# A change to a kernel

A Trainium2 kernel in raw Bass. Each change is traced through the code before it is run; then its result is given, and at the end why.

## The inputs

From the reference program:

~~~python
kernel_name = 'mk_seq_postln_d1_jaxref_r8_22b81a'
_drawn_inputs = setup_inputs
def setup_inputs(seed: int=0):
    np.random.seed(seed)
    _w = jnp.asarray
    def _L0_attn_setup():
        import jax, jax.numpy as jnp
        import numpy as np
        DIM = 512
        N_HEADS = 32
        N_KV_HEADS = 8
        HEAD_DIM = DIM // N_HEADS
        N_REP = N_HEADS // N_KV_HEADS
        ROPE_BASE = 500000.0
        B, S = (2, 256)
        def _rope_cos_sin(seq_len, head_dim):
            inv_freq = 1.0 / ROPE_BASE ** (jnp.arange(0, head_dim, 2, dtype=jnp.float32) / head_dim)
            t = jnp.arange(seq_len, dtype=jnp.float32)
            freqs = jnp.outer(t, inv_freq)
            return (jnp.cos(freqs), jnp.sin(freqs))
        def _apply_rope(x, cos, sin):
            half = x.shape[-1] // 2
            x1, x2 = (x[..., :half], x[..., half:])
            return jnp.concatenate([x1 * cos - x2 * sin, x2 * cos + x1 * sin], axis=-1)
        key = jax.random.key(seed)
        k1, k2, k3 = jax.random.split(key, 3)
        x = jax.random.normal(k1, (B, S, DIM), dtype=jnp.float32)
        qkv_out = (N_HEADS + 2 * N_KV_HEADS) * HEAD_DIM
        w_qkv = jax.random.normal(k2, (qkv_out, DIM), dtype=jnp.float32) * DIM ** (-0.5)
        w_o = jax.random.normal(k3, (DIM, DIM), dtype=jnp.float32) * DIM ** (-0.5)
        return {'x': x, 'w_qkv': w_qkv, 'w_o': w_o}
    _L0_attn_in = _L0_attn_setup()
    def _L0_ffn_setup():
        import jax, jax.numpy as jnp
        import numpy as np
        B, S, D, O, E, R = (4, 256, 512, 512, 8, 16)
        SCALING = 32.0 / 16.0
        MAX_THRESHOLD = 0.125
        key = jax.random.key(seed)
        ks = jax.random.split(key, 8)
        return {'x': jax.random.normal(ks[0], (B, S, D), jnp.float32), 'W_base': jax.random.normal(ks[1], (O, D), jnp.float32) * (1.0 / np.sqrt(D)), 'b_base': jax.random.normal(ks[2], (O,), jnp.float32) * 0.02, 'W_gate': jax.random.normal(ks[3], (E, D), jnp.float32) * (1.0 / np.sqrt(D)), 'W_thr': jax.random.normal(ks[4], (D,), jnp.float32) * (1.0 / np.sqrt(D)), 'b_thr': jax.random.normal(ks[5], (1,), jnp.float32) * 0.02, 'A_w': jax.random.normal(ks[6], (E, R, D), jnp.float32) * (1.0 / np.sqrt(D)), 'B_w': jax.random.normal(ks[7], (E, O, R), jnp.float32) * (1.0 / np.sqrt(R))}
    _L0_ffn_in = _L0_ffn_setup()
    _d = {'L0_attn_x': _L0_attn_in['x'], 'L0_attn_w_qkv': _L0_attn_in['w_qkv'], 'L0_attn_w_o': _L0_attn_in['w_o'], 'L0_ffn_W_base': _L0_ffn_in['W_base'], 'L0_ffn_b_base': _L0_ffn_in['b_base'], 'L0_ffn_W_gate': _L0_ffn_in['W_gate'], 'L0_ffn_W_thr': _L0_ffn_in['W_thr'], 'L0_ffn_b_thr': _L0_ffn_in['b_thr'], 'L0_ffn_A_w': _L0_ffn_in['A_w'], 'L0_ffn_B_w': _L0_ffn_in['B_w']}
    _x0 = _d['L0_attn_x']
    _d['L0_attn_x'] = jax.random.normal(jax.random.fold_in(jax.random.key(seed), 1), (4, 256, 512), dtype=_x0.dtype)
    del _x0
    return _d
def setup_inputs(seed=0):
    import zlib
    import numpy as np
    out = dict(_drawn_inputs(seed))
    spreads = {}
    factors = {'L0_ffn_b_base': 5.53}
    for name, (base, spread) in spreads.items():
        noise = np.random.default_rng([zlib.crc32(name.encode()), seed]).standard_normal(out[name].shape)
        drawn = base * np.exp(spread * noise) if base else spread * noise
        out[name] = jnp.asarray(drawn.astype(out[name].dtype))
    for name, factor in factors.items():
        out[name] = (out[name] * factor).astype(out[name].dtype)
    return out
~~~

## The kernel

This version passes the check below. Parts that the changes do not touch are left out, as marked.

~~~python
from contextlib import ExitStack
import math
import concourse.bass as bass
from concourse import mybir
F32 = mybir.dt.float32
F32R = mybir.dt.float32r
BF16 = mybir.dt.bfloat16
F16 = mybir.dt.float16
ALU = mybir.AluOpType
ACT = mybir.ActivationFunctionType
AX = mybir.AxisListType
P = 128
B, S, D = 4, 256, 512
NT = S // P
KC = D // P
G, R, DH = 8, 4, 16
H = G * R
QK = (R + 1) * P
QKV = QK + G * DH
E, LR = 8, 16
AG = E * LR + E + 2
EPS = 1e-5
SCALING = 2.0
MAX_THRESHOLD = 0.125
SCALE = 1.0 / math.sqrt(DH)
Q_PARTS = (0, 1, 0, 1, 2, 0)
K_PARTS = (0, 0, 1, 1, 0, 2)
ROWS = 16 * len(Q_PARTS)
PAIRS = G // 2
QUAD = 2 * DH
UNITS = B * G
PCOLS = R * S + R * P
MASKED = -1e37
WARM_UP = 56
WAIT_WARM = 12
PROBS = 3
GROUP = 2
GROUPS = G // GROUP
V_RING = 3
LAG_ST, LAG_PV = 4, 5
STEPS = UNITS + LAG_PV
PLAN = {
# ... lines 43 to 53 left out
HEAD = (("qkv", 1, 0), ("qkv", 1, 1))
EVACUATED = {0: HEAD[1:]}
SPLIT_STEP = {(1, 0): 0, (1, 1): 1, (1, 2): 2, (2, 0): 6, (2, 1): 7, (2, 2): 7, (3, 0): 14, (3, 1): 15, (3, 2): 18}
FILL_STEP = {1: 3, 2: 11, 3: 20}
CHUNK_STEP = (2, 3, 4, 5, 6, 7, 8, 9, 10, 12)
X_HIGH_STEP, X_LOW_STEP = 3, 6
KINDS = {"q": "qkv", "w": "wo", "y": "yT", "a": "adapt", "f": "ffn", "h": "hT"}
X_TOK_STEP = (11, 17, 25, 33)
def build(nc, xT, x, wqkv, wo, wb, ag, bw, bbase, bthr, tab, out):
    ctx = ExitStack()
    with ctx:
        def sb(name, shape, dt):
            return ctx.enter_context(nc.sbuf_tensor(name, shape, dt))
        def sem(name):
            return ctx.enter_context(nc.semaphore(name))
        raw = sb("raw", [P, 3 * QKV], F32)
        s_buf, y_buf = (raw[:, i * NT * D:(i + 1) * NT * D].rearrange("p (t d) -> p t d", t=NT) for i in range(2))
        h_w = raw[:, 2 * NT * D:2 * NT * D + NT * E * LR].rearrange("p (t n) -> p t n", t=NT)
# ... lines 72 to 101 left out
        mean_var = sb("mean_var", [P, NT, 2], F32)
        var_eps = sb("var_eps", [P, NT], F32)
        rstd = sb("rstd", [P, NT], F32)
# ... lines 105 to 115 left out
        late_hT = [spare_hi[:, 2 * KC * S + i * S:2 * KC * S + (i + 1) * S].rearrange("p (t q) -> p t q", t=NT)
                   for i in range(2)]
        ident = sb("ident", [P, P], F32)
# ... lines 119 to 123 left out
        half = sb("half", [P, NT], F32)
        score = [ctx.enter_context(nc.psum_tensor(f"score{i}", [P, 512], F32)) for i in range(2)]
        st = [ctx.enter_context(nc.psum_tensor(f"st{i}", [P, 512], F32)) for i in range(2)]
        o_ps = ctx.enter_context(nc.psum_tensor("o_ps", [P, 512], F32))
        accs = [ctx.enter_context(nc.psum_tensor(f"acc{i}", [P, 512], F32)) for i in range(2)]
        turn_ps = ctx.enter_context(nc.psum_tensor("turn", [P, 512], F32))
        raw_in = [sem(f"raw_in{i}") for i in range(3)]
        raw_hi = sem("raw_hi")
        raw_lo = sem("raw_lo")
        first_in = [sem(f"first_in{i}") for i in range(4)]
        xT_in, x_in, small_in, tab_in = sem("xT_in"), sem("x_in"), sem("small_in"), sem("tab_in")
        xT_hi_done, xT_lo_done = sem("xT_hi_done"), sem("xT_lo_done")
        consts, ones = sem("consts"), sem("ones")
        acc_full, acc_free, h_copied = sem("acc_full"), sem("acc_free"), sem("h_copied")
        turn_full, turn_free = sem("turn_full"), sem("turn_free")
        swap_done, rope_done, rest_done = sem("swap_done"), sem("rope_done"), sem("rest_done")
        v_step = sem("v_step")
        k_full, rest_first = sem("k_full"), sem("rest_first")
        part_done = [sem(f"part_done{i}") for i in range(3)]
        aug_in = [sem(f"aug_in{i}") for i in range(2)]
        max_in = [sem(f"max_in{i}") for i in range(2)]
        score_full, score_free = sem("score_full"), sem("score_free")
        st_full, exp_done, masked = sem("st_full"), sem("exp_done"), sem("masked")
        pv_done, o_read, attn_done, attn_hi, attn_lo = sem("pv_done"), sem("o_read"), sem("attn_done"), sem("attn_hi"), sem("attn_lo")
        turn_hi = sem("turn_hi")
        stat_done, rstd_done, ln_done, yb_done = sem("stat_done"), sem("rstd_done"), sem("ln_done"), sem("yb_done")
        gate_act, gate_dve, hw_done = sem("gate_act"), sem("gate_dve"), sem("hw_done")
        dve_chain, pool_chain = sem("dve_chain"), sem("pool_chain")
        stored = [sem(f"stored{i}") for i in range(NT)]
        def s_of(b):
            return late_s if b % 2 else s_buf
        def y_of(b):
            return late_y if b % 2 else y_buf
        def yT_of(b):
            return late_yT if b % 2 else (yT_hi, yT_lo)
        def hT_of(b):
            return late_hT if b % 2 else (hT_hi, hT_lo)
        LN, EVAC = ("wo", "ffn"), ("qkv", "wo", "ffn")
        ACC, TURN = ("qkv", "wo", "adapt", "ffn"), ("max", "yT", "hT")
        def pieces(j, late):
            found = []
            for word in PLAN.get(j, "|").split("|")[late].split():
                name, _, q = word.partition(".")
                found.append(((KINDS[name[0]], int(name[1]), int(name[2])), int(q) if q else None))
            return found
        def turns(j, late):
            now = [task for task, q in pieces(j, late) if q is None]
            if not late and j % GROUP == 0 and 0 < j <= UNITS:
                now.insert(0, ("max", (j - 1) // G, (j // GROUP - 1) % GROUPS))
            return now
        def dense_of(j):
            return [task for late in (False, True) for task, q in pieces(j, late) if q == 3]
        def evacuated(j):
            return [*EVACUATED.get(j, ()), *dense_of(j - 1)]
# ... lines 178 to 180 left out
        def nth(task, kinds):
            return sum(t[0] in kinds for t in order[:order.index(task)])
# ... lines 183 to 191 left out
        def bank(task):
            return banks[task]
        def value_bank(b):
            return bank(("qkv", b, 2)) if b else st[1]
        def last_user(task):
            users = [t for t in begun if banks[t] is banks[task]]
            i = users.index(task)
            return users[i - 1] if i else None
# ... lines 200 to 208 left out
        def held(n):
            if n < first_chunks:
                place = (raw[:, 0:2 * S], raw[:, 2 * S:4 * S], raw[:, 4 * S:8 * S], x_tok[:, :, :].rearrange("p t d -> p (t d)"))[n]
                return place.rearrange("p (k n) -> p k n", n=S)
            return raw[:, slot(n) * QKV:slot(n) * QKV + chunks[n][1]]
        def slot(n):
            return (n - first_chunks) % 3
        def landed(n):
            return first_in[n] if n < first_chunks else raw_in[slot(n)]
        def arrived(n):
            return 16 if n < first_chunks else 16 * ((n - first_chunks) // 3 + 1)
        def turned_pair(n):
            if n == 0 or n > 2:
                return swapped[:, :], roped_cos[:, :]
            return prob[:, n - 1, 0:2 * S], prob[:, n - 1, 2 * S:4 * S]
        chunk_step = {n: CHUNK_STEP[n - first_chunks] for n in range(first_chunks, len(chunks))}
        def copies(b):
            return 2 * len(Q_PARTS) * (b // 2 + 1) + (Q_PARTS.count(0) if b % 2 == 0 else 0)
        block = ctx.enter_context(nc.Block())
        @block.sync
        def _(sp):
            def load_chunk(n):
                if n >= first_chunks:
                    sp.wait_ge(raw_lo, max(n - 2, first_chunks))
                sp.dma_start(held(n), chunks[n][0]).then_inc(landed(n), 16)
            def load_xT(b):
                if b:
                    sp.wait_ge(xT_lo_done, b)
                sp.dma_start(xT_raw[:, :, :], xT[b]).then_inc(xT_in, 16)
            def fill_aug(b, kinds):
                i = b % 2
                if b >= 2:
                    sp.wait_ge(st_full, 3 * G * (b - 1))
                for n in kinds:
                    sp.wait_ge(part_done[n], 3 * (b + 1))
                    for s in range(len(Q_PARTS)):
                        if Q_PARTS[s] == n:
# ... lines 246 to 250 left out
            def fill_first(tasks, kinds):
                heads = slice(2 * tasks[0], 2 * tasks[-1] + 2)
                for n in kinds:
                    sp.wait_ge(part_done[n], 3 if n == 2 else tasks[-1] + 1)
                    for s in range(len(Q_PARTS)):
                        if Q_PARTS[s] == n:
                            q = q_aug[0][s:ROWS:len(Q_PARTS), :, :].rearrange("p (g r) t -> p g r t", r=R)
                            sp.dma_start(q[:, :, heads, :], part[n][:, heads, :]).then_inc(aug_in[0], 16)
            def fill_max(b, k):
                n = GROUPS * b + k
                sp.wait_ge(turn_free, nth(("max", b, k), TURN) + 1)
                for c in range(2):
                    sp.dma_start(q_aug[b % 2][ROWS + c:ROWS + c + 1, GROUP * R * k:GROUP * R * (k + 1), :],
                                 m_part[c][:, :]).then_inc(max_in[n % 2], 16)
            load_xT(0)
            for n in range(first_chunks):
                load_chunk(n)
            sp.dma_start(tables[:, :, :], tab).then_inc(tab_in, 16)
            load_xT(1)
            sp.dma_start(b_row[:, :], bbase).then_inc(small_in, 16)
            sp.dma_start(b_thr[:, :], bthr).then_inc(small_in, 16)
            fill_first((0,), (0,))
            load_xT(2)
            fill_first((1,), (0,))
            fill_first((0, 1), (1,))
            fill_first((0, 1), (2,))
            sp.dma_start(k_aug[0][K_PARTS.index(2):ROWS:len(K_PARTS), :, :], part[2][:, R, :]).then_inc(aug_in[0], 16)
            def store(b, t):
                sp.wait_ge(ln_done, nth(("ffn", b, t), LN) + 1)
                sp.dma_start(out[b][:, t, :], s_of(b)[:, t, :]).then_inc(stored[t], 16)
            for j in range(STEPS):
                for n in chunk_step:
                    if chunk_step[n] == j + 1:
                        load_chunk(n)
                if j == 0:
                    load_xT(3)
                for b in range(B):
                    if j == X_TOK_STEP[b]:
                        if b:
                            sp.wait_ge(acc_free, nth(("wo", b - 1, 1), EVAC) + 1)
                        sp.dma_start(x_tok[:, :, :], x[b]).then_inc(x_in, 16)
                for kind, b, t in turns(j, False):
                    if kind == "max":
                        fill_max(b, t)
                for b in range(1, B):
                    if j == FILL_STEP[b]:
                        fill_aug(b, (0,))
                    if j == FILL_STEP[b] + 1:
                        fill_aug(b, (1, 2))
                for kind, b, t in dense_of(j - 2):
                    if kind == "ffn":
                        store(b, t)
            for kind, b, t in dense_of(STEPS - 1) + dense_of(STEPS):
                if kind == "ffn":
                    store(b, t)
            for t in range(NT):
                sp.wait_ge(stored[t], 16 * B)
        @block.tensor
        def _(pe):
            def take(task, kinds, full, free):
                n = nth(task, kinds)
                if n:
                    pe.wait_ge(free, n)
            def three(dst, a_hi, a_lo, b_hi, b_lo, first, last):
                pe.matmul(dst, a_hi, b_hi, start=first, stop=False)
                pe.matmul(dst, a_hi, b_lo, start=False, stop=False)
                return pe.matmul(dst, a_lo, b_hi, start=False, stop=last)
            def bank_free(task):
                owner = last_user(task)
                if owner is None:
                    if task in tail:
                        pe.wait_ge(score_free, 3 * UNITS)
                elif owner[0] == "adapt":
                    pe.wait_ge(h_copied, owner[1] + 1)
                else:
                    pe.wait_ge(acc_free, nth(owner, EVAC) + 1)
            def dense_quarter(task, q):
                kind, b, t = task
# ... lines 329 to 355 left out
                elif kind == "adapt":
                    tt = q // 2
                    pe.wait_ge(turn_free, nth(("yT", b, tt), TURN) + 1)
                    for k in (2 * (q % 2), 2 * (q % 2) + 1):
                        if b == 0 and q == 0:
# ... lines 361 to 363 left out
                else:
# ... lines 365 to 372 left out
                    else:
                        if q == 0:
                            pe.wait_ge(turn_free, nth(("yT", b, t), TURN) + 1)
                        last = three(acc[:, :], yT_of(b)[0][:, t, q, :], yT_of(b)[1][:, t, q, :], wb_hi[:, q, :], wb_lo[:, q, :],
                                     q == 0, False)
                    if kind == "ffn" and q == KC - 1 and b < B - 1:
                        pe.wait_ge(turn_free, nth(("hT", b, t), TURN) + 1)
                        last = three(acc[:, :], hT_of(b)[0][:, t, :], hT_of(b)[1][:, t, :], bw_hi[:, :], bw_lo[:, :], False, True)
                if q == 3 and not (kind == "ffn" and b == B - 1):
                    last.then_inc(acc_full, 1)
            def adapters(t):
                pe.wait_ge(turn_free, nth(("hT", B - 1, t), TURN) + 1)
                three(bank(("ffn", B - 1, t))[:, :], late_hT[0][:, t, :], late_hT[1][:, t, :], bw_hi[:, :], bw_lo[:, :],
                      False, True).then_inc(acc_full, 1)
# ... lines 387 to 440 left out
                        last = pe.matmul(o_ps[QUAD * r:QUAD * (r + 1), odd * S + kb * P:(odd + 1) * S],
                                         v_one[:, b % V_RING, kb, g, :], (late if kb else early)[:, r, :],
                                         start=(not odd and kb == 0), stop=True, skip_group_check=True)
                last.then_inc(pv_done, 1)
            def max_turn(b, k):
                take(("max", b, k), TURN, turn_full, turn_free)
                pe.wait_ge(score_free, 3 * GROUP * (GROUPS * b + k + 1))
                pe.transpose(turn_ps[0:NT * GROUP * R, 0:P], neg_max[:, (GROUPS * b + k) % 2, :, :].rearrange("p h t -> p (h t)"),
                             ident[:, :]).then_inc(turn_full, 1)
            def turn_rows(task, src, ready, count):
                take(task, TURN, turn_full, turn_free)
                pe.wait_ge(ready, count)
                for k in range(KC):
                    last = pe.transpose(turn_ps[:, k * P:(k + 1) * P], src[:, k * P:(k + 1) * P], ident[:, :])
                last.then_inc(turn_full, 1)
            def turn(task):
                kind, b, t = task
                if kind == "max":
                    max_turn(b, t)
                if kind == "yT":
                    turn_rows(task, y_of(b)[:, t, :], ln_done, nth(("wo", b, t), LN) + 1)
                if kind == "hT":
                    take(task, TURN, turn_full, turn_free)
                    pe.wait_ge(hw_done, b + 1)
                    pe.transpose(turn_ps[:, 0:P], h_w[:, t, :], ident[:, :]).then_inc(turn_full, 1)
            def dense(j, late):
                for task, q in pieces(j, late):
                    if q is None:
                        turn(task)
                    else:
                        dense_quarter(task, q)
            pe.wait_ge(consts, 2)
            for _ in range(WARM_UP):
                pe.matmul(score[0][:, 0:P], ident_b[:, :], ident_b[:, :], start=True, stop=True)
            for i in range(3):
                for q in range(4):
                    dense_quarter(("qkv", 0, i), q)
            for task in HEAD:
                for q in range(4):
                    dense_quarter(task, q)
            for q in range(2):
                dense_quarter(("qkv", 1, 2), q)
            for _ in range(WAIT_WARM):
                pe.matmul(score[1][:, 0:P], ident_b[:, :], ident_b[:, :], start=True, stop=True)
            for j in range(STEPS):
                first, second, third = j < UNITS, 0 <= j - LAG_ST < UNITS, 0 <= j - LAG_PV < UNITS
                if second:
# ... lines 488 to 507 left out
        def _(act):
            def high(n):
                act.wait_ge(landed(n), arrived(n))
                _, _, hi, _, scale = chunks[n]
                act.activation(hi, held(n), ACT.Copy, scale=scale).then_inc(raw_hi, 1)
            def x_high(b):
                act.wait_ge(xT_in, 16 * (b + 1))
                if b == 2:
                    act.wait_ge(acc_full, nth(("qkv", 0, 2), ACC) + 1)
                act.activation(x_home[b][0], xT_raw[:, :, :], ACT.Copy).then_inc(xT_hi_done, 1)
            def value_copy(b):
                acc = value_bank(b)
                act.wait_ge(acc_full, nth(("qkv", b, 2), ACC) + 1)
                if b >= V_RING:
                    act.wait_ge(pv_done, G * (b - V_RING + 1))
                if b == 0:
                    act.wait_ge(consts, 5)
                act.activation(v_one[:, b % V_RING, :, :, 0:DH].rearrange("p t g d -> p (t g) d"),
                               acc[:, S:2 * S].rearrange("p (n d) -> p n d", d=DH), ACT.Copy).then_inc(v_step, 1)
            def qkv(b, i):
                acc = bank(("qkv", b, i))
# ... lines 529 to 536 left out
                swapped = turned_pair(n)[0]
                act.activation(swapped[0:64, 0:w], acc[64:128, 0:w], ACT.Copy).then_inc(swap_done, 1)
                act.activation(swapped[64:128, 0:w], acc[0:64, 0:w], ACT.Copy).then_inc(swap_done, 1)
                if i == 2 and b:
                    value_copy(b)
            def exps(u, n):
                i = u % PROBS
                if u >= PROBS and n == 0:
                    act.wait_ge(pv_done, u - PROBS + 1)
                use = 3 * u + n
                act.wait_ge(st_full, use + 1)
                act.activation(prob[:, i, n * 512:(n + 1) * 512], st[use % 2][:, :], ACT.Exp, scale=SCALE).then_inc(exp_done, 1)
            def attn_high(n):
                b, pair = divmod(n, PAIRS)
                act.wait_ge(attn_done, n + 1)
                if n == PAIRS:
                    act.wait_ge(acc_full, nth(("qkv", 1, 2), ACC) + 1)
                if b >= 2 and pair == 0:
                    act.wait_ge(acc_full, nth(("wo", b - 2, NT - 1), ACC) + 1)
                act.activation(aT_hi[:, b % 2, pair, :], attn[:, n % 2, :], ACT.Copy).then_inc(attn_hi, 1)
            def turned(task):
                kind, b, t = task
                act.wait_ge(turn_full, nth(task, TURN) + 1)
                if b == 0:
                    act.wait_ge(acc_full, nth(("qkv", 3, 2), ACC) + 1)
                if b >= 2:
                    act.wait_ge(acc_full, nth(("ffn", b - 2, t), ACC) + 1)
                act.activation(yT_of(b)[0][:, t, :, :].rearrange("p k q -> p (k q)"), turn_ps[:, :], ACT.Copy).then_inc(turn_hi, 1)
            def h_turned(task):
                kind, b, t = task
                act.wait_ge(turn_full, nth(task, TURN) + 1)
                if b >= 2:
                    act.wait_ge(acc_full, nth(("ffn", b - 2, t), ACC) + 1)
                act.activation(hT_of(b)[0][:, t, :], turn_ps[:, 0:P], ACT.Copy).then_inc(turn_hi, 1)
            def adapt(task):
                kind, b, t = task
                act.wait_ge(acc_full, nth(task, ACC) + 1)
                if b:
                    act.wait_ge(hw_done, b)
                act.activation(h_raw[:, :, :], bank(task)[:, :].rearrange("p (t n) -> p t n", t=NT)[:, :, 0:AG],
                               ACT.Copy).then_inc(h_copied, 1)
            def normalize(n, src, dst, t):
                act.wait_ge(rstd_done, n + 1)
                act.activation(dst, src, ACT.Identity, bias=shift[:, t:t + 1],
                               scale=rstd[:, t:t + 1]).then_inc(ln_done, 1)
            def turn(task):
                if task[0] == "yT":
                    turned(task)
                if task[0] == "hT":
                    h_turned(task)
            def gate(b):
                act.wait_ge(gate_dve, b + 1)
                if b == 0:
                    act.wait_ge(consts, 4)
                for t in range(NT):
                    act.activation(gate_e[:, t, :], h_raw[:, t, E * LR:E * LR + E], ACT.Exp, bias=neg_top[:, t:t + 1],
                                   accum_out=gate_c[:, 0, t:t + 1]).then_inc(gate_act, 1)
                act.activation(gate_c[:, 1, :], h_raw[:, :, AG - 2], ACT.Exp, scale=-1.0,
                               bias=b_thr[:, 0:1]).then_inc(gate_act, 1)
            def tiles_of(i):
                return slice(2 * i, min(2 * i + 2, R + 1))
            def split_first(b, i):
                act.wait_ge(rope_done, 3 * b + i + 1)
                if b:
                    act.wait_ge(aug_in[(b - 1) % 2], 16 * copies(b - 1))
                act.activation(part[0][:, tiles_of(i), :], qk[:, tiles_of(i), :], ACT.Copy).then_inc(part_done[0], 1)
            def split_second(b, i):
                if b == 0 and i == 0:
                    act.wait_ge(rest_first, 1)
                else:
                    act.wait_ge(rest_done, 3 * b + i)
                act.activation(part[1][:, tiles_of(i), :], qk[:, tiles_of(i), :], ACT.Copy).then_inc(part_done[1], 1)
            x_high(0)
            for n in range(first_chunks):
# ... lines 611 to 614 left out
            split_first(0, 0)
            qkv(0, 2)
            split_first(0, 1)
            split_second(0, 0)
            split_first(0, 2)
            split_second(0, 1)
            split_second(0, 2)
            for n in (0, 1):
                act.wait_ge(part_done[n], 3)
                for s in range(len(K_PARTS)):
                    if K_PARTS[s] == n:
                        act.dma_start(k_aug[0][s:ROWS:len(K_PARTS), :, :], part[n][:, R, :]).then_inc(aug_in[0], 16)
            qkv(1, 0)
            value_copy(0)
            x_high(2)
            def layer_norm(task):
                kind, b, t = task
                if kind == "wo":
                    normalize(nth(task, LN), s_of(b)[:, t, :], y_of(b)[:, t, :], t)
                if kind == "ffn":
                    normalize(nth(task, LN), y_of(b)[:, t, :], s_of(b)[:, t, :], t)
            for j in range(STEPS):
                second = 0 <= j - LAG_ST < UNITS
                if second:
                    exps(j - LAG_ST, 0)
                    exps(j - LAG_ST, 1)
                for task in dense_of(j - 2):
                    layer_norm(task)
                if second:
                    exps(j - LAG_ST, 2)
                for task in turns(j, False):
                    turn(task)
                for kind, b, t in evacuated(j):
                    if kind == "qkv":
                        qkv(b, t)
                    if kind == "adapt":
                        adapt((kind, b, t))
                if j < STEPS - 1 and 0 <= j - LAG_PV - 1 and (j - LAG_PV - 1) % 2:
                    attn_high((j - LAG_PV - 1) // 2)
                for b in range(1, B):
                    for i in range(3):
                        if SPLIT_STEP[b, i] == j - 1:
                            split_second(b, i)
                for b in range(1, B):
                    for i in range(3):
                        if SPLIT_STEP[b, i] == j:
                            split_first(b, i)
                for kind, b, t in dense_of(j - 1):
                    if kind == "adapt":
                        gate(b)
                if j == STEPS - 1:
                    attn_high((j - LAG_PV) // 2)
                for n in chunk_step:
                    if chunk_step[n] == j:
                        high(n)
                if j == X_HIGH_STEP:
                    x_high(3)
            b = B - 1
            turn(("hT", b - 1, 0))
            layer_norm(("wo", b, 0))
            turn(("yT", b, 0))
            turn(("hT", b - 1, 1))
            layer_norm(("wo", b, 1))
            turn(("yT", b, 1))
            layer_norm(("ffn", b - 1, 0))
            adapt(("adapt", b, 0))
            gate(b)
            turn(("hT", b, 0))
            turn(("hT", b, 1))
            layer_norm(("ffn", b - 1, 1))
            layer_norm(("ffn", b, 0))
            layer_norm(("ffn", b, 1))
        @block.vector
        def _(dve):
            links = [0]
            def link(ins):
                links[0] += 1
                ins.then_inc(dve_chain, 1)
                dve.wait_ge(dve_chain, links[0])
            def low(n):
                dve.wait_ge(raw_hi, n + 1)
                _, _, hi, lo, scale = chunks[n]
                dve.scalar_tensor_tensor(lo, held(n), scale, hi.bitcast(F32), ALU.mult,
                                         ALU.subtract).then_inc(raw_lo, 1)
            def x_low(b):
                dve.wait_ge(xT_hi_done, b + 1)
                dve.tensor_tensor(x_home[b][1], xT_raw[:, :, :], x_home[b][0].bitcast(F32),
                                  ALU.subtract).then_inc(xT_lo_done, 1)
            def qkv(b, i):
                n = 3 * b + i
                acc = bank(("qkv", b, i))
                if n == 2:
                    dve.wait_ge(k_full, 1)
# ... lines 708 to 722 left out
            def maximum(u, i):
                b, g = divmod(u, G)
                n = u // GROUP
                if u % GROUP == 0 and i == 0 and n >= 2:
                    dve.wait_ge(turn_full, nth(("max", (n - 2) // GROUPS, (n - 2) % GROUPS), TURN) + 1)
                t, first, heads = ((0, 0, 4), (1, 0, 2), (1, 2, 2))[i]
                use = 3 * u + i
# ... lines 730 to 734 left out
            def max_parts(b, k):
                n = GROUPS * b + k
                dve.wait_ge(turn_full, nth(("max", b, k), TURN) + 1)
                if n:
                    dve.wait_ge(max_in[(n - 1) % 2], 32 * ((n - 1) // 2 + 1))
                src = turn_ps[0:NT * GROUP * R, 0:P]
                link(dve.tensor_copy(m_part[0][:, :], src))
                dve.tensor_tensor(m_part[1][:, :], src, m_part[0][:, :], ALU.subtract).then_inc(turn_free, 1)
            def normalize(n):
                dve.wait_ge(pv_done, 2 * n + 2)
                dve.transpose(o_turn[:, :, :, :].rearrange("p o k c -> p (o k c)"), o_ps[:, :]).then_inc(o_read, 1)
                dve.wait_ge(o_read, n + 1)
                link(dve.reciprocal(o_inv[:, :, :], o_turn[:, :, :, DH]))
                o_norm = o_turn[:, 0, :, :]
                link(dve.tensor_tensor(o_norm.rearrange("p k (o d) -> p k o d", o=2), o_turn[:, :, :, 0:DH].rearrange("p o k d -> p k o d"),
                                       o_inv[:, :, :].rearrange("p o k -> p k o").unsqueeze(3).broadcast_to(
                                           [P, S // QUAD, 2, DH]), ALU.mult))
                if n >= 2:
                    dve.wait_ge(attn_lo, n - 1)
                dve.transpose(attn[:, n % 2, :], o_norm.rearrange("p k c -> p (k c)")).then_inc(attn_done, 1)
            def turned(task):
                kind, b, t = task
                dve.wait_ge(turn_hi, nth(task, ("yT", "hT")) + 1)
                if kind == "hT":
                    hi, lo, src = hT_of(b)[0][:, t, :], hT_of(b)[1][:, t, :], turn_ps[:, 0:P]
                else:
                    hi, lo = (x_[:, t, :, :].rearrange("p k q -> p (k q)") for x_ in yT_of(b))
                    src = turn_ps[:, :]
                dve.tensor_tensor(lo, src, hi.bitcast(F32), ALU.subtract).then_inc(turn_free, 1)
            def residual(task):
                kind, b, t = task
                dve.wait_ge(acc_full, nth(task, ACC) + 1)
                if nth(task, LN) >= 2:
                    dve.wait_ge(ln_done, nth(task, LN) - 1)
                if kind == "wo":
                    dve.wait_ge(x_in, 16 * (b + 1))
                    if b >= 2:
                        dve.wait_ge(stored[t], 16 * (b - 1))
                    res, dst = x_tok[:, t, :], s_of(b)[:, t, :]
                else:
                    dve.wait_ge(yb_done, NT * b + t + 1)
                    res, dst = s_of(b)[:, t, :], y_of(b)[:, t, :]
                dve.tensor_tensor(dst, bank(task)[:, :], res, ALU.add).then_inc(acc_free, 1)
            def moments(task):
                kind, b, t = task
                dve.wait_ge(acc_free, nth(task, EVAC) + 1)
                link(dve.bn_stats(stats[:, t, :], (s_of(b) if kind == "wo" else y_of(b))[:, t, :]))
                dve.bn_aggr(mean_var[:, t, :], stats[:, t, :]).then_inc(stat_done, 1)
            def chained(ins):
                links[0] += 1
                ins.then_inc(dve_chain, 1)
            def after_chained():
                dve.wait_ge(dve_chain, links[0])
            wide = [P, NT, E]
            def gate_top(b):
                dve.wait_ge(h_copied, b + 1)
                dve.tensor_reduce(neg_top[:, :], h_raw[:, :, E * LR:E * LR + E], AX.X, ALU.max,
                                  negate=True).then_inc(gate_dve, 1)
            def gate_one(b):
                dve.wait_ge(gate_act, 3 * (b + 1))
                chained(dve.tensor_scalar(gate_c[:, 1, :], gate_c[:, 1, :], 1.0, None, ALU.add))
            def gate_inverse(b):
                after_chained()
                link(dve.reciprocal(gate_r[:, :, :], gate_c[:, :, :]))
                dve.tensor_scalar(gate_t[:, :], gate_r[:, 1, :], MAX_THRESHOLD, None, ALU.mult)
                chained(dve.tensor_tensor(gate_w[:, :, :], gate_e[:, :, :],
                                          gate_r[:, 0, :].unsqueeze(2).broadcast_to(wide), ALU.mult))
            def gate_threshold(b):
                after_chained()
                link(dve.tensor_tensor(gate_w[:, :, :], gate_w[:, :, :],
                                       gate_t[:, :].unsqueeze(2).broadcast_to(wide), ALU.subtract))
                chained(dve.tensor_scalar(gate_w[:, :, :], gate_w[:, :, :], 0.0, None, ALU.max))
            def gate_sum(b):
                after_chained()
                link(dve.tensor_reduce(w_sum[:, :], gate_w[:, :, :], AX.X, ALU.add))
                chained(dve.scalar_tensor_tensor(w_sum[:, :], w_sum[:, :], 0.0, w_sum[:, :], ALU.is_equal, ALU.add))
            def gate_weights(b):
                after_chained()
                link(dve.reciprocal(w_inv[:, :], w_sum[:, :]))
                link(dve.tensor_tensor(gate_w[:, :, :], gate_w[:, :, :],
                                       w_inv[:, :].unsqueeze(2).broadcast_to(wide), ALU.mult))
                if b:
                    dve.wait_ge(turn_full, nth(("hT", b - 1, NT - 1), TURN) + 1)
                for t in range(NT):
                    ins = dve.tensor_tensor(h_w[:, t, :].rearrange("p (e r) -> p e r", e=E),
                                            h_raw[:, t, 0:E * LR].rearrange("p (e r) -> p e r", e=E),
                                            gate_w[:, t, :].unsqueeze(2).broadcast_to([P, E, LR]), ALU.mult)
                ins.then_inc(hw_done, 1)
            def turn(task):
                if task[0] == "max":
                    max_parts(task[1], task[2])
                else:
                    turned(task)
            def rotate(i):
                tiles = 2 if i < 2 else 1
                sin = tables[:, 1:2, :].broadcast_to([P, tiles, S])
                swapped = turned_pair(i)[0]
                swap = swapped[:, 0:tiles * S].rearrange("p (i t) -> p i t", i=tiles)
                chained(dve.tensor_tensor(swap, swap, sin, ALU.mult))
            def rotate_add(i):
                tiles = 2 if i < 2 else 1
                swapped, roped_cos = turned_pair(i)
                after_chained()
                dve.tensor_tensor(qk[:, 2 * i:2 * i + tiles, :].rearrange("p i t -> p (i t)"), roped_cos[:, 0:tiles * S],
                                  swapped[:, 0:tiles * S], ALU.add).then_inc(rope_done, 1)
            def split_first(i):
                c = slice(2 * i, min(2 * i + 2, R + 1))
                dve.wait_ge(part_done[0], i + 1)
                dve.tensor_tensor(qk[:, c, :], qk[:, c, :], part[0][:, c, :], ALU.subtract).then_inc(rest_done, 1)
            def split_second(i):
                c = slice(2 * i, min(2 * i + 2, R + 1))
                dve.wait_ge(part_done[1], i + 1)
                dve.wait_ge(rest_done, i)
                dve.tensor_tensor(part[2][:, c, :], qk[:, c, :], part[1][:, c, :], ALU.subtract).then_inc(part_done[2], 1)
            for i in range(2):
                dve.memset(k_aug[i][ROWS:ROWS + 2, :, :], 1.0).then_inc(ones, 1)
            x_low(0)
            for n in range(first_chunks):
                low(n)
            qkv(0, 0)
            rotate(0)
            rotate_add(0)
            qkv(0, 1)
            rotate(1)
            rotate_add(1)
            qkv(0, 2)
            rotate(2)
            rotate_add(2)
            split_first(1)
            split_first(2)
            split_second(1)
            split_second(2)
            qkv(1, 0)
            def statistics(task):
                residual(task)
                moments(task)
            for j in range(STEPS):
                first = j < UNITS
                gates = [b for kind, b, t in dense_of(j - 1) if kind == "adapt"]
                if first:
                    maximum(j, 0)
                    maximum(j, 1)
                for task in turns(j, False):
                    if task[0] == "max":
                        turn(task)
                if j >= UNITS and (j - LAG_PV) % 2 and j < STEPS - 1:
                    normalize((j - LAG_PV) // 2)
                for b in gates:
                    gate_top(b)
                for task in dense_of(j - 1):
                    if task[0] in LN:
                        statistics(task)
                for task in turns(j, False):
                    if task[0] == "hT":
                        turn(task)
                if first:
                    maximum(j, 2)
                for task in turns(j, False):
# ... lines 893 to 907 left out
                    normalize((j - LAG_PV) // 2)
                for kind, b, t in dense_of(j - 2):
                    if kind == "adapt":
                        gate_sum(b)
                        gate_weights(b)
            b = B - 1
            gate_sum(b - 1)
            gate_weights(b - 1)
            statistics(("wo", b, 0))
            turn(("hT", b - 1, 0))
            statistics(("wo", b, 1))
            turn(("yT", b, 0))
            turn(("hT", b - 1, 1))
            turn(("yT", b, 1))
            statistics(("ffn", b - 1, 0))
            gate_top(b)
            gate_one(b)
            gate_inverse(b)
            gate_threshold(b)
            gate_sum(b)
            gate_weights(b)
            residual(("ffn", b - 1, 1))
            turn(("hT", b, 0))
            turn(("hT", b, 1))
            moments(("ffn", b - 1, 1))
            statistics(("ffn", b, 0))
            statistics(("ffn", b, 1))
        @block.gpsimd
        def _(pool):
            links = [0]
            def link(ins):
                links[0] += 1
                ins.then_inc(pool_chain, 1)
                pool.wait_ge(pool_chain, links[0])
            link(pool.memset(ident[:, :], 1.0))
            link(pool.memset(mask_b[:, :], 0.0))
            link(pool.memset(ident_b[:, :], 1.0))
            diagonal = dict(compare_op=ALU.is_equal, fill=0.0, base=0, pattern=[[-1, P]], channel_multiplier=1)
            pool.affine_select(out=ident[:, :], in_=ident[:, :], **diagonal).then_inc(consts, 1)
            pool.affine_select(out=ident_b[:, :], in_=ident_b[:, :], **diagonal).then_inc(consts, 1)
            pool.affine_select(out=mask_b[:, :], in_=mask_b[:, :], compare_op=ALU.is_ge, fill=MASKED, base=0,
                               pattern=[[-1, P]], channel_multiplier=1).then_inc(consts, 1)
            pool.memset(half[:, :], -0.5)
            pool.memset(v_one[:, :, :, :, :], 1.0).then_inc(consts, 1)
            pool.wait_ge(small_in, 32)
            pool.tensor_scalar(b_thr[:, :], b_thr[:, :], -1.0, 0.0, ALU.mult, ALU.add).then_inc(consts, 1)
            def qkv(b, i):
                n = 3 * b + i
                tiles = 2 if i < 2 else 1
# ... lines 957 to 964 left out
                pool.tensor_tensor(qk[:, 2 * i:2 * i + tiles, :].rearrange("p i t -> p (i t)"), roped_cos[:, 0:w],
                                   swapped[:, 0:w], ALU.add).then_inc(rope_done, 1)
            def split_first(b, i):
                c = slice(2 * i, min(2 * i + 2, R + 1))
                pool.wait_ge(part_done[0], 3 * b + i + 1)
                pool.tensor_tensor(qk[:, c, :], qk[:, c, :], part[0][:, c, :],
                                   ALU.subtract).then_inc(rest_done if b else rest_first, 1)
            def x_low(b):
                pool.wait_ge(xT_hi_done, b + 1)
                pool.tensor_tensor(x_home[b][1], xT_raw[:, :, :], x_home[b][0].bitcast(F32),
                                   ALU.subtract).then_inc(xT_lo_done, 1)
            def split_second(b, i):
                c = slice(2 * i, min(2 * i + 2, R + 1))
                pool.wait_ge(part_done[1], 3 * b + i + 1)
                if b == 0:
                    pool.wait_ge(rest_first, 1)
                else:
                    pool.wait_ge(rest_done, 3 * b + i)
                pool.tensor_tensor(part[2][:, c, :], qk[:, c, :], part[1][:, c, :], ALU.subtract).then_inc(part_done[2], 1)
            def mask(u):
                i = u % PROBS
                for c, width in ((0, S), (R * S, P)):
                    pool.wait_ge(exp_done, 3 * u + (3 if c else 2))
                    v = prob[:, i, c:c + R * width].rearrange("p (r q) -> p r q", r=R)[:, :, 0:P]
                    pool.affine_select(out=v, in_=v, compare_op=ALU.is_ge, fill=0.0, base=0,
                                       pattern=[[0, R], [1, P]], channel_multiplier=-1).then_inc(masked, 1)
            def attn_low(n):
                b, pair = divmod(n, PAIRS)
                pool.wait_ge(attn_hi, n + 1)
                pool.tensor_tensor(aT_lo[:, b % 2, pair, :], attn[:, n % 2, :], aT_hi[:, b % 2, pair, :].bitcast(F32),
                                   ALU.subtract).then_inc(attn_lo, 1)
            def inverse_deviation(n, t):
                pool.wait_ge(stat_done, n + 1)
                link(pool.tensor_scalar(var_eps[:, t:t + 1], mean_var[:, t, 1:2], EPS, 0.0, ALU.add, ALU.add))
                link(pool.tensor_tensor(rstd[:, t:t + 1], var_eps[:, t:t + 1], half[:, t:t + 1], ALU.pow))
                pool.tensor_scalar(shift[:, t:t + 1], mean_var[:, t, 0:1], rstd[:, t:t + 1], -1.0, ALU.mult,
                                   ALU.mult).then_inc(rstd_done, 1)
            x_low(1)
            split_first(0, 0)
# ... lines 1004 to 1006 left out
            def add_bias(b, t):
                pool.wait_ge(ln_done, nth(("wo", b, t), LN) + 1)
                pool.tensor_tensor(s_of(b)[:, t, :], y_of(b)[:, t, :], b_row[:, :], ALU.add).then_inc(yb_done, 1)
            for j in range(STEPS):
                if 0 <= j - LAG_ST < UNITS:
# ... lines 1012 to 1019 left out
                        qkv(b, t)
                for b in range(1, B):
                    for i in range(3):
                        if SPLIT_STEP[b, i] == j - 1:
                            split_second(b, i)
                for b in range(1, B):
                    for i in range(3):
                        if SPLIT_STEP[b, i] == j:
                            split_first(b, i)
                for task in dense_of(j - 1):
                    if task[0] in LN:
                        inverse_deviation(nth(task, LN), task[2])
                if j == STEPS - 1:
                    attn_low((j - LAG_PV) // 2)
            b = B - 1
            for t in range(NT):
                inverse_deviation(nth(("wo", b, t), LN), t)
            add_bias(b, 0)
            inverse_deviation(nth(("ffn", b - 1, 0), LN), 0)
            add_bias(b, 1)
            inverse_deviation(nth(("ffn", b - 1, 1), LN), 1)
            for t in range(NT):
                inverse_deviation(nth(("ffn", b, t), LN), t)
def kernel(L0_attn_x, L0_attn_w_qkv, L0_attn_w_o, L0_ffn_W_base, L0_ffn_b_base, L0_ffn_W_gate, L0_ffn_W_thr,
           L0_ffn_b_thr, L0_ffn_A_w, L0_ffn_B_w):
    import numpy as np
    import concourse.bacc as bacc
    from concourse.bass_utils import run_bass_kernel_spmd
    x = np.asarray(L0_attn_x)
    half_, freq, group = np.meshgrid(np.arange(2), np.arange(DH // 2), np.arange(G), indexing="ij")
    within = half_ * (DH // 2) + freq
    cols = [((R * group + r) * DH + within).ravel() for r in range(R)]
    cols += [(H * DH + group * DH + within).ravel(), np.arange(H * DH + G * DH, H * DH + 2 * G * DH)]
    cols = np.concatenate(cols)
    def chunked(w):
        return np.ascontiguousarray(w.T.reshape(KC, P, w.shape[0]).transpose(1, 0, 2))
    a_w = np.asarray(L0_ffn_A_w).reshape(E * LR, D)
    adapter = np.concatenate([a_w, np.asarray(L0_ffn_W_gate), np.asarray(L0_ffn_W_thr)[None],
                              np.zeros((1, D), np.float32)])
    quad, odd, dim = np.meshgrid(np.arange(R), np.arange(2), np.arange(DH), indexing="ij")
    rows = np.concatenate([((R * (2 * pair + odd) + quad) * DH + dim).ravel() for pair in range(PAIRS)])
    inv_freq = (1.0 / 500000.0 ** (np.arange(0, DH, 2, dtype=np.float32) / np.float32(DH))).astype(np.float32)
    angle = np.outer(np.arange(S, dtype=np.float32), inv_freq).astype(np.float32)
    cos, sin = np.cos(angle), np.sin(angle)
    f = freq.ravel()
    sign = np.where(half_.ravel() == 0, -1.0, 1.0).astype(np.float32)
    tab = np.stack([cos[:, f].T, sin[:, f].T * sign[:, None]], axis=1).astype(np.float32)
    arrays = {
        "xT": np.ascontiguousarray(x.reshape(B, S, KC, P).transpose(0, 3, 2, 1)),
        "x": np.ascontiguousarray(x),
        "wqkv": chunked(np.asarray(L0_attn_w_qkv)[cols]),
        "wo": chunked(np.asarray(L0_attn_w_o)[:, rows]),
        "wb": chunked(np.asarray(L0_ffn_W_base)),
        "ag": chunked(adapter).reshape(P, KC * AG),
        "bw": np.ascontiguousarray(np.asarray(L0_ffn_B_w).transpose(0, 2, 1).reshape(E * LR, D)),
        "bbase": np.ascontiguousarray(np.broadcast_to(np.asarray(L0_ffn_b_base), (P, D))),
        "bthr": np.ascontiguousarray(np.broadcast_to(np.asarray(L0_ffn_b_thr), (P, 1))),
        "tab": np.ascontiguousarray(tab),
    }
    nc = bacc.Bacc("TRN2", target_bir_lowering=False, num_devices=1)
    aps = {n: nc.dram_tensor(f"in_{n}", a.shape, mybir.dt.from_np(a.dtype), kind="ExternalInput").ap()
           for n, a in arrays.items()}
    out = nc.dram_tensor("out", (B, S, D), F32, kind="ExternalOutput").ap()
    by_row = "b (t p) d -> b p t d"
    build(nc, aps["xT"], aps["x"].rearrange(by_row, p=P), aps["wqkv"], aps["wo"], aps["wb"], aps["ag"], aps["bw"],
          aps["bbase"], aps["bthr"], aps["tab"], out.rearrange(by_row, p=P))
    r = run_bass_kernel_spmd(nc, [{f"in_{n}": a for n, a in arrays.items()}], core_ids=[0])
    return r.results[0]["out"]
~~~

## The check

Each version is built for the chip and then run in the instruction-level simulator with its race detector on. The run must end, and the outputs must be finite and agree with the reference within bounds. A version can fail by a data race, a semaphore race, a deadlock, NaN or inf, wrong values, a read of memory that it has not written, or a refusal by the build. The simulator fills memory that was never written with NaN and refuses most reads of bytes that still belong to an earlier tile.

## Change 1, to the kernel above

~~~diff
--- before.py
+++ after.py
@@ -148,6 +148,7 @@
         turn_hi = sem("turn_hi")
         stat_done, rstd_done, ln_done, yb_done = sem("stat_done"), sem("rstd_done"), sem("ln_done"), sem("yb_done")
         gate_act, gate_dve, hw_done = sem("gate_act"), sem("gate_dve"), sem("hw_done")
+        var_done = sem("var_done")
         dve_chain, pool_chain = sem("dve_chain"), sem("pool_chain")
         stored = [sem(f"stored{i}") for i in range(NT)]
         def s_of(b):
@@ -459,10 +460,12 @@
                     max_turn(b, t)
                 if kind == "yT":
                     turn_rows(task, y_of(b)[:, t, :], ln_done, nth(("wo", b, t), LN) + 1)
-                if kind == "hT":
+                if kind == "hT" and (b, t) != (B - 1, 1):
                     take(task, TURN, turn_full, turn_free)
                     pe.wait_ge(hw_done, b + 1)
                     pe.transpose(turn_ps[:, 0:P], h_w[:, t, :], ident[:, :]).then_inc(turn_full, 1)
+                if kind == "hT" and (b, t) == (B - 1, 1):
+                    pe.transpose(turn_ps[:, P:2 * P], h_w[:, t, :], ident[:, :]).then_inc(turn_full, 1)
             def dense(j, late):
                 for task, q in pieces(j, late):
                     if q is None:
@@ -633,6 +636,9 @@
                     normalize(nth(task, LN), s_of(b)[:, t, :], y_of(b)[:, t, :], t)
                 if kind == "ffn":
                     normalize(nth(task, LN), y_of(b)[:, t, :], s_of(b)[:, t, :], t)
+            def last_h_turned():
+                act.wait_ge(turn_full, nth(("hT", B - 1, 1), TURN) + 1)
+                act.activation(late_hT[0][:, :, :].rearrange("p t q -> p (t q)"), turn_ps[:, 0:2 * P], ACT.Copy).then_inc(turn_hi, 2)
             for j in range(STEPS):
                 second = 0 <= j - LAG_ST < UNITS
                 if second:
@@ -676,14 +682,12 @@
             turn(("hT", b - 1, 1))
             layer_norm(("wo", b, 1))
             turn(("yT", b, 1))
-            layer_norm(("ffn", b - 1, 0))
             adapt(("adapt", b, 0))
             gate(b)
-            turn(("hT", b, 0))
-            turn(("hT", b, 1))
+            layer_norm(("ffn", b - 1, 0))
+            last_h_turned()
             layer_norm(("ffn", b - 1, 1))
             layer_norm(("ffn", b, 0))
-            layer_norm(("ffn", b, 1))
         @block.vector
         def _(dve):
             links = [0]
@@ -868,6 +872,19 @@
             def statistics(task):
                 residual(task)
                 moments(task)
+            def last_h_low():
+                dve.wait_ge(turn_hi, nth(("hT", B - 1, 1), ("yT", "hT")) + 1)
+                hi, lo = (x_[:, :, :].rearrange("p t q -> p (t q)") for x_ in late_hT)
+                dve.tensor_tensor(lo, turn_ps[:, 0:2 * P], hi.bitcast(F32), ALU.subtract).then_inc(turn_free, 2)
+            def variance(task):
+                n, t = nth(task, LN), task[2]
+                dve.wait_ge(stat_done, n + 1)
+                dve.tensor_scalar(var_eps[:, t:t + 1], mean_var[:, t, 1:2], EPS, 0.0, ALU.add, ALU.add).then_inc(var_done, 1)
+            def last_normalize(task):
+                kind, b, t = task
+                dve.wait_ge(rstd_done, nth(task, LN) + 1)
+                dve.tensor_scalar(s_of(b)[:, t, :], y_of(b)[:, t, :], mean_var[:, t, 0:1], rstd[:, t:t + 1], ALU.subtract,
+                                  ALU.mult).then_inc(ln_done, 1)
             for j in range(STEPS):
                 first = j < UNITS
                 gates = [b for kind, b, t in dense_of(j - 1) if kind == "adapt"]
@@ -926,12 +943,12 @@
             gate_threshold(b)
             gate_sum(b)
             gate_weights(b)
-            residual(("ffn", b - 1, 1))
-            turn(("hT", b, 0))
-            turn(("hT", b, 1))
-            moments(("ffn", b - 1, 1))
+            statistics(("ffn", b - 1, 1))
+            last_h_low()
             statistics(("ffn", b, 0))
             statistics(("ffn", b, 1))
+            variance(("ffn", b, 1))
+            last_normalize(("ffn", b, 1))
         @block.gpsimd
         def _(pool):
             links = [0]
@@ -1038,8 +1055,9 @@
             inverse_deviation(nth(("ffn", b - 1, 0), LN), 0)
             add_bias(b, 1)
             inverse_deviation(nth(("ffn", b - 1, 1), LN), 1)
-            for t in range(NT):
-                inverse_deviation(nth(("ffn", b, t), LN), t)
+            inverse_deviation(nth(("ffn", b, 0), LN), 0)
+            pool.wait_ge(var_done, 1)
+            pool.tensor_tensor(rstd[:, 1:2], var_eps[:, 1:2], half[:, 1:2], ALU.pow).then_inc(rstd_done, 1)
 def kernel(L0_attn_x, L0_attn_w_qkv, L0_attn_w_o, L0_ffn_W_base, L0_ffn_b_base, L0_ffn_W_gate, L0_ffn_W_thr,
            L0_ffn_b_thr, L0_ffn_A_w, L0_ffn_B_w):
     import numpy as np
~~~

### Trace

1. The diff, hunk by hunk.
 - A new semaphore `var_done`.
 - PE `turn`: hT (3,1) goes to `turn_ps[:, P:2 * P]` with neither `take` nor the `hw_done` wait.
 - ACT: new `last_h_turned`, which copies `turn_ps[:, 0:2 * P]` to both tiles of `late_hT[0]` and adds 2 to `turn_hi`.
 - ACT tail: ffn (2,0) normalisation moves after `gate(b)`, the two hT turns become one call, and `layer_norm(("ffn", b, 1))` is gone.
 - DVE: new `last_h_low` (`turn_free` +2), `variance` (`var_eps`, `var_done`) and `last_normalize` (`s_of(3)`, `ln_done`).
 - DVE tail: `statistics(("ffn", b - 1, 1))` comes before `last_h_low`; two calls are added at the end.
 - Pool tail: the last `inverse_deviation` becomes a wait on `var_done` and one `pow` into `rstd[:, 1:2]`.

2. PE transposes. hT (3,0) still runs `take` and `pe.wait_ge(hw_done, b + 1)`, so `hw_done` is at 4. That increment sits on the last `h_w` write, tile 1. hT (3,1) follows it on the same queue and reads `h_w[:, 1, :]`. Could it overwrite something unread in the turn bank? Its removed wait protected columns 0:128, which it no longer writes. The previous occupant, yT (3,1), was read before `turn_free` let hT (3,0) through. ACT waits for both `turn_full` increments, so no reader shares the bank with the second write. 2 × 128 fp32 is 1 KiB, within the 2 KiB bank.

3. Placement of the two turns. `adapters(0)` waits on `turn_free`, which now rises only after both transposes. Were `adapters(0)` issued between them, PE would hang. The PE tail is among the lines left out, so the order cannot be read; nothing printed puts `adapters` between the turns.

4. `last_h_turned`. `late_hT[0]` is one S-wide slice viewed as t=2, q=128, so `p (t q)` is 256 columns and matches the source. The removed wait was `acc_full` for ffn (1,t), the previous reader of `late_hT`. ACT has already passed `adapt(("adapt", 3, 0))`, whose `acc_full` target is a later count in PE's order than ffn (1,1), so the old readers are finished.

5. Counts. Let n be `nth(("hT", 3, 1), ("yT", "hT"))`. Before the copy `turn_hi` is n-1; +2 gives n+1, exactly what `last_h_low` waits for. `turn_free` likewise jumps past both `adapters` targets. The Trainium skill's overview says compute semaphores increment by 1; whether an increment of 2 on a compute instruction is refused is not stated. The low part is written from PSUM (one tensor input) and SBUF, which is legal for VectorE.

6. Does the reordered ACT tail make a cycle? `adapt` needs PE and `hw_done` at 3. `gate` needs `gate_top`, which follows `statistics(("ffn", 2, 0))` on DVE. With LN indices inferred from the tail order, wo (3,0) 10, wo (3,1) 11, ffn (2,0) 12, ffn (2,1) 13, ffn (3,0) 14, ffn (3,1) 15, that residual needs `ln_done` at 11, given by wo (3,0), normalised before `adapt`. ffn (2,1) needs 12, given by wo (3,1). ffn (3,0) needs 13, given by ffn (2,0), which ACT issues before `last_h_turned`. No printed cycle.

7. `variance` for index 15. `dve.wait_ge(stat_done, n + 1)` is 16, so `bn_aggr` has completed; this wait is needed, because the DRAIN does not make a same-engine read after write safe (the Trainium skill, VectorE page). Can the write to `var_eps[:, 1:2]` meet Pool's old read? Pool's index-13 `pow` is linked before `rstd_done` reaches 14; ACT's ffn (2,1) follows that and makes `ln_done` 14; the residual of ffn (3,1) waits for `nth - 1` = 14. Closed by that chain.

8. Pool's `pow` reads `var_eps` after `var_done` is 1. The last old `rstd[:, 1:2]` reader is ACT's ffn (2,1), finished before `ln_done` 14, hence before `var_done`. `rstd_done` goes 15, then 16, both from Pool's FIFO queue.

9. Data of `last_normalize`. It waits for `rstd_done` at 16. `y_of(3)[:, 1, :]` was waited through `acc_free` in `moments`; `mean_var` through `stat_done`. `s_of(3)[:, 1, :]` was last read by the residual, already complete. Two fp32 `[P, 1]` scalars share a dtype. (y - mean) · rstd equals the former scale-and-shift. The values are right.

10. The increment of `last_normalize`: who raises `ln_done` now? ACT raises it for indices 0 to 14, ending with `layer_norm(("ffn", b, 0))`: 14 → 15 if it is alone. DVE raises it for index 15. SP's `store(3, 0)` runs `sp.wait_ge(ln_done, nth(("ffn", b, t), LN) + 1)`, that is 15, then reads `s_of(3)[:, 0, :]`. `store(3, 1)` waits for 16.

11. Is DVE's increment ordered after ACT's fifteenth? Work back from `last_normalize`: `rstd_done` 16 comes from Pool, whose index-14 work precedes it but does not involve the completion of ACT's ffn (3,0). `var_done` comes from DVE. The residual of ffn (3,1) waits only for `ln_done` 14, which is ACT's ffn (2,1), not its ffn (3,0). `acc_full` comes from PE; `adapters` depends on `turn_free`, after `last_h_turned`, which ACT issues before its last two normalisations. No edge leads from ACT's ffn (3,0) to DVE's increment.

12. The consequence. ACT may be pending on index 14 after `rstd_done` is 15 while DVE runs residual, moments, variance and `last_normalize`. If DVE's increment lands first, `ln_done` is 14 + 1 = 15 and SP's wait for 15 passes with `s_of(3)[:, 0, :]` not yet normalised. Formerly one queue, ACT, made both increments. In the likely timing ACT finishes first, since DVE has several more instructions and a Pool round trip, so values would come out right; but the wait can be met by either of two unordered increments.

13. Weighing. The `ln_done` fault lies in the program's ordering, independent of which engine is quicker, so a detector that checks ordering should report it. The same gap would permit a data race on `s_of(3)` tile 0, but as a consequence of the ambiguous wait. The unseen PE tail and the increment by 2 are lesser risks with nothing printed against them. The forecast is a semaphore race on `ln_done`, at the store of ffn (3,0).

Verdict before the run: it fails with a semaphore race (chance of passing: 7 in 100).

### Result

The version failed with a semaphore race.

~~~text
SemaphoreRace: DVE (I-3585) increments semaphore 148:ln_done from 15 to 16 and is not ordered after SP (I-217)'s wait for it >= 15, which can be met by Activation (I-2791) (incremented it to 15) and also by this update: on hardware the wait may pass after either.
~~~

## Trying a fix

Steps 10 to 12 found this fault: SP's wait for `ln_done` at 15 is `store(3, 0)`, Activation's increment is ffn (3,0), and DVE's 15 to 16 is `last_normalize`. DVE must wait for 15 first; this keeps its normalisation and the single count.

~~~diff
--- before.py
+++ after.py
@@ -884,4 +884,5 @@
                 kind, b, t = task
                 dve.wait_ge(rstd_done, nth(task, LN) + 1)
+                dve.wait_ge(ln_done, nth(task, LN))
                 dve.tensor_scalar(s_of(b)[:, t, :], y_of(b)[:, t, :], mean_var[:, t, 0:1], rstd[:, t:t + 1], ALU.subtract,
                                   ALU.mult).then_inc(ln_done, 1)
~~~

`nth(task, LN)` is 15 here, so DVE adds to `ln_done` only after the fifteen increments that SP's wait counts. ACT's ffn (3,0) needs only index 14 of DVE's statistics and Pool's `rstd_done`, both issued before the new wait, so no cycle appears. `turn_hi` and `turn_free` each keep one incrementing engine. What remains is a fault hidden behind the first one, likely small: the unseen PE tail or the increments of 2. Chance of passing: 93 in 100.

The patched version passed the check.

The run confirms that ordering DVE's increment after ACT's clears the check; the patched version was not run on a chip. It cures the fault and gives up any overlap of `last_normalize` with ACT's ffn (3,0). "DVE must wait" is too strong: a semaphore of its own, awaited in `store(3, 1)`, would serve. "needs only" is false: ACT's queue first passes `act.wait_ge(turn_full, nth(("hT", B - 1, 1), TURN) + 1)`, fed by PE. PE's tail is among the lines left out, so that no cycle exists there rests on the run.

## Why change 1 failed

The rule that decides is that an increment which a wait did not count, but by which the wait can also be met, races with it when it is ordered neither after that wait nor after the increments that the wait counted. Before the change, ACT's queue made every `ln_done` increment, and that order protected the stores.

A chip can be harmed: the Trainium skill's overview says the engines are unsynchronized, so on a late ACT the store could send tile 0 of `s_of(3)` before it is normalised. ACT probably finishes first; not run.

The trace in hindsight. The forecast was right, and steps 10 to 12 decided it. Step 3 left the order of the PE tail open, and the indices in step 6 were inferred; the message's counts fit the inference. The patched version keeps the paired transposes and both increments of 2, so those doubts are settled for the simulator only. The further fault of step 13, a data race on tile 0 of `s_of(3)`, is closed by the same wait, since `ln_done` now reaches 15 only through ACT.

To carry over. When a change moves the last of a series of increments to another engine, list every wait on that semaphore that does not count the moved increment, and check that this increment is ordered after each such wait or after the increments that the wait counts; otherwise an earlier count can be reached by the wrong update.
